# Repacked pair products for the first MLP layer, a two-tile gather ring, and a new interleaving of gather, lookup and MLP steps

A Trainium2 kernel in raw Bass, reviewed for correctness before it was run.

## The reference

~~~python
import numpy as np
import jax
import jax.numpy as jnp
def _softmax(x, axis=-1):
    return jax.nn.softmax(x, axis=axis)
def _gelu(x):
    return jax.nn.gelu(x, approximate=True)
def _silu(x):
    return jax.nn.silu(x)
def _sigmoid(x):
    return jax.nn.sigmoid(x)
def _layernorm(x, axis=-1, eps=1e-05):
    m = jnp.mean(x, axis=axis, keepdims=True)
    v = jnp.var(x, axis=axis, keepdims=True)
    return (x - m) / jnp.sqrt(v + eps)
def _scatter_add(tgt, idx, src, axis=0):
    return tgt.at[idx].add(src)
def _segment_sum(src, seg, n):
    return jax.ops.segment_sum(src, seg, n)
kernel_name = 'mk_dlrm_tower_d1_rec_r8_b0b5d6'
def setup_inputs(seed: int=0):
    np.random.seed(seed)
    _w = jnp.asarray
    def _rec_inputs():
        import jax
        import jax.numpy as jnp
        _tk = jax.random.key(seed)
        dense_ctx = jax.random.normal(jax.random.fold_in(_tk, 190), (2048, 16), jnp.float32)
        ids = jnp.stack([jax.random.randint(jax.random.fold_in(_tk, 200 + f), (2048,), 0, v, jnp.int32) for f, v in enumerate([1250, 125000, 12500, 1000, 1250, 1000, 1250, 1250, 1250, 1250, 12500, 1250, 1250, 1250, 12500, 12500, 12500, 1000, 12500, 12500, 1250, 1000, 12500, 1250, 1000, 1250, 1250])], axis=1)
        tbl_0 = 0.05 * jax.random.normal(jax.random.fold_in(_tk, 500 + 0), (1250, 128), jnp.float32)
        tbl_1 = 0.05 * jax.random.normal(jax.random.fold_in(_tk, 500 + 1), (125000, 128), jnp.float32)
        tbl_2 = 0.05 * jax.random.normal(jax.random.fold_in(_tk, 500 + 2), (12500, 128), jnp.float32)
        tbl_3 = 0.05 * jax.random.normal(jax.random.fold_in(_tk, 500 + 3), (1000, 128), jnp.float32)
        tbl_4 = 0.05 * jax.random.normal(jax.random.fold_in(_tk, 500 + 4), (1250, 128), jnp.float32)
        tbl_5 = 0.05 * jax.random.normal(jax.random.fold_in(_tk, 500 + 5), (1000, 128), jnp.float32)
        tbl_6 = 0.05 * jax.random.normal(jax.random.fold_in(_tk, 500 + 6), (1250, 128), jnp.float32)
        tbl_7 = 0.05 * jax.random.normal(jax.random.fold_in(_tk, 500 + 7), (1250, 128), jnp.float32)
        tbl_8 = 0.05 * jax.random.normal(jax.random.fold_in(_tk, 500 + 8), (1250, 128), jnp.float32)
        tbl_9 = 0.05 * jax.random.normal(jax.random.fold_in(_tk, 500 + 9), (1250, 128), jnp.float32)
        tbl_10 = 0.05 * jax.random.normal(jax.random.fold_in(_tk, 500 + 10), (12500, 128), jnp.float32)
        tbl_11 = 0.05 * jax.random.normal(jax.random.fold_in(_tk, 500 + 11), (1250, 128), jnp.float32)
        tbl_12 = 0.05 * jax.random.normal(jax.random.fold_in(_tk, 500 + 12), (1250, 128), jnp.float32)
        tbl_13 = 0.05 * jax.random.normal(jax.random.fold_in(_tk, 500 + 13), (1250, 128), jnp.float32)
        tbl_14 = 0.05 * jax.random.normal(jax.random.fold_in(_tk, 500 + 14), (12500, 128), jnp.float32)
        tbl_15 = 0.05 * jax.random.normal(jax.random.fold_in(_tk, 500 + 15), (12500, 128), jnp.float32)
        tbl_16 = 0.05 * jax.random.normal(jax.random.fold_in(_tk, 500 + 16), (12500, 128), jnp.float32)
        tbl_17 = 0.05 * jax.random.normal(jax.random.fold_in(_tk, 500 + 17), (1000, 128), jnp.float32)
        tbl_18 = 0.05 * jax.random.normal(jax.random.fold_in(_tk, 500 + 18), (12500, 128), jnp.float32)
        tbl_19 = 0.05 * jax.random.normal(jax.random.fold_in(_tk, 500 + 19), (12500, 128), jnp.float32)
        tbl_20 = 0.05 * jax.random.normal(jax.random.fold_in(_tk, 500 + 20), (1250, 128), jnp.float32)
        tbl_21 = 0.05 * jax.random.normal(jax.random.fold_in(_tk, 500 + 21), (1000, 128), jnp.float32)
        tbl_22 = 0.05 * jax.random.normal(jax.random.fold_in(_tk, 500 + 22), (12500, 128), jnp.float32)
        tbl_23 = 0.05 * jax.random.normal(jax.random.fold_in(_tk, 500 + 23), (1250, 128), jnp.float32)
        tbl_24 = 0.05 * jax.random.normal(jax.random.fold_in(_tk, 500 + 24), (1000, 128), jnp.float32)
        tbl_25 = 0.05 * jax.random.normal(jax.random.fold_in(_tk, 500 + 25), (1250, 128), jnp.float32)
        tbl_26 = 0.05 * jax.random.normal(jax.random.fold_in(_tk, 500 + 26), (1250, 128), jnp.float32)
        _rk = jax.random.fold_in(_tk, 7)
        W_top1 = 0.0521996 * jax.random.normal(jax.random.fold_in(_tk, 801), (367, 512), jnp.float32)
        W_top2 = 0.0441942 * jax.random.normal(jax.random.fold_in(_tk, 802), (512, 256), jnp.float32)
        W_top3 = 0.0625 * jax.random.normal(jax.random.fold_in(_tk, 803), (256, 1), jnp.float32)
        b_top1 = jnp.zeros((512,), jnp.float32)
        b_top2 = jnp.zeros((256,), jnp.float32)
        return (dense_ctx, ids, tbl_0, tbl_1, tbl_2, tbl_3, tbl_4, tbl_5, tbl_6, tbl_7, tbl_8, tbl_9, tbl_10, tbl_11, tbl_12, tbl_13, tbl_14, tbl_15, tbl_16, tbl_17, tbl_18, tbl_19, tbl_20, tbl_21, tbl_22, tbl_23, tbl_24, tbl_25, tbl_26, W_top1, b_top1, W_top2, b_top2, W_top3)
    dense_ctx, ids, tbl_0, tbl_1, tbl_2, tbl_3, tbl_4, tbl_5, tbl_6, tbl_7, tbl_8, tbl_9, tbl_10, tbl_11, tbl_12, tbl_13, tbl_14, tbl_15, tbl_16, tbl_17, tbl_18, tbl_19, tbl_20, tbl_21, tbl_22, tbl_23, tbl_24, tbl_25, tbl_26, W_top1, b_top1, W_top2, b_top2, W_top3 = _rec_inputs()
    def _L0_rec_setup():
        import jax, jax.numpy as jnp
        import numpy as np
        B, F, D = (2048, 27, 128)
        _TRIL_I, _TRIL_J = np.tril_indices(F, k=-1)
        key = jax.random.key(seed)
        features = jax.random.normal(key, (B, F, D), dtype=jnp.float32)
        return {'features': features}
    _L0_rec_all = _L0_rec_setup()
    _L0_rec_in = {k: v for k, v in _L0_rec_all.items() if k in ()}
    del _L0_rec_all
    return {'dense_ctx': dense_ctx, 'ids': ids, 'tbl_0': tbl_0, 'tbl_1': tbl_1, 'tbl_2': tbl_2, 'tbl_3': tbl_3, 'tbl_4': tbl_4, 'tbl_5': tbl_5, 'tbl_6': tbl_6, 'tbl_7': tbl_7, 'tbl_8': tbl_8, 'tbl_9': tbl_9, 'tbl_10': tbl_10, 'tbl_11': tbl_11, 'tbl_12': tbl_12, 'tbl_13': tbl_13, 'tbl_14': tbl_14, 'tbl_15': tbl_15, 'tbl_16': tbl_16, 'tbl_17': tbl_17, 'tbl_18': tbl_18, 'tbl_19': tbl_19, 'tbl_20': tbl_20, 'tbl_21': tbl_21, 'tbl_22': tbl_22, 'tbl_23': tbl_23, 'tbl_24': tbl_24, 'tbl_25': tbl_25, 'tbl_26': tbl_26, 'W_top1': W_top1, 'b_top1': b_top1, 'W_top2': W_top2, 'b_top2': b_top2, 'W_top3': W_top3}
def reference(dense_ctx, ids, tbl_0, tbl_1, tbl_2, tbl_3, tbl_4, tbl_5, tbl_6, tbl_7, tbl_8, tbl_9, tbl_10, tbl_11, tbl_12, tbl_13, tbl_14, tbl_15, tbl_16, tbl_17, tbl_18, tbl_19, tbl_20, tbl_21, tbl_22, tbl_23, tbl_24, tbl_25, tbl_26, W_top1, b_top1, W_top2, b_top2, W_top3):
    import jax
    import jax.numpy as jnp
    def _L0_rec_ref(features):
        import jax, jax.numpy as jnp
        import numpy as np
        B, F, D = (2048, 27, 128)
        _TRIL_I, _TRIL_J = np.tril_indices(F, k=-1)
        xactions = jnp.einsum('bfd,bgd->bfg', features, features)
        activations = xactions[:, _TRIL_I, _TRIL_J]
        return activations
    e = jnp.stack([tbl_0[ids[:, 0]], tbl_1[ids[:, 1]], tbl_2[ids[:, 2]], tbl_3[ids[:, 3]], tbl_4[ids[:, 4]], tbl_5[ids[:, 5]], tbl_6[ids[:, 6]], tbl_7[ids[:, 7]], tbl_8[ids[:, 8]], tbl_9[ids[:, 9]], tbl_10[ids[:, 10]], tbl_11[ids[:, 11]], tbl_12[ids[:, 12]], tbl_13[ids[:, 13]], tbl_14[ids[:, 14]], tbl_15[ids[:, 15]], tbl_16[ids[:, 16]], tbl_17[ids[:, 17]], tbl_18[ids[:, 18]], tbl_19[ids[:, 19]], tbl_20[ids[:, 20]], tbl_21[ids[:, 21]], tbl_22[ids[:, 22]], tbl_23[ids[:, 23]], tbl_24[ids[:, 24]], tbl_25[ids[:, 25]], tbl_26[ids[:, 26]]], axis=1)
    z = _L0_rec_ref(e)
    z = z.reshape(z.shape[0], -1)
    h = jnp.concatenate([z, dense_ctx], axis=1)
    h = jnp.maximum(h @ W_top1 + b_top1, 0.0)
    h = jnp.maximum(h @ W_top2 + b_top2, 0.0)
    y = h @ W_top3
    return y
_drawn_inputs = setup_inputs
def setup_inputs(seed=0):
    import zlib
    import numpy as np
    out = dict(_drawn_inputs(seed))
    spreads = {'b_top1': (0.0, 0.1), 'b_top2': (0.0, 0.1)}
    factors = {}
    for name, (base, spread) in spreads.items():
        noise = np.random.default_rng([zlib.crc32(name.encode()), seed]).standard_normal(out[name].shape)
        drawn = base * np.exp(spread * noise) if base else spread * noise
        out[name] = jnp.asarray(drawn.astype(out[name].dtype))
    for name, factor in factors.items():
        out[name] = (out[name] * factor).astype(out[name].dtype)
    return out
~~~

## The kernel before

This version passed the check below.

~~~python
from contextlib import ExitStack
import numpy as np
import concourse.bass as bass
from concourse import mybir
F32 = mybir.dt.float32
F32R = mybir.dt.float32r
I32 = mybir.dt.int32
U32 = mybir.dt.uint32
ALU = mybir.AluOpType
ACT = mybir.ActivationFunctionType
P = 128
BATCH = 2048
FEATURES = 27
DIM = 128
DENSE = 16
VOCAB = [1250, 125000, 12500, 1000, 1250, 1000, 1250, 1250, 1250, 1250, 12500, 1250, 1250, 1250,
         12500, 12500, 12500, 1000, 12500, 12500, 1250, 1000, 12500, 1250, 1000, 1250, 1250]
HIDDEN1, HIDDEN2 = 512, 256
N_HOT = 8
HOT = sorted(range(FEATURES), key=lambda f: (VOCAB[f], f))[:N_HOT]
COLD = [f for f in range(FEATURES) if f not in HOT]
N_COLD = len(COLD)
ORDER = COLD + HOT
HOT_ROWS = 125
HOT_CHUNKS = [VOCAB[f] // HOT_ROWS for f in HOT]
MAX_CHUNKS = max(HOT_CHUNKS)
CHUNK_AT = [sum(HOT_CHUNKS[:k]) for k in range(N_HOT)]
ALL_CHUNKS = sum(HOT_CHUNKS)
TILES = BATCH // P
GROUP_TILES = 2
COLS = GROUP_TILES * P
GROUPS = TILES // GROUP_TILES
ROW_RING = 4
HOT_RING = 2
STRIPS = 4
STRIP = COLS // STRIPS
PAIR_COLS = FEATURES - 1
BANK_ROWS = 16
PAIR_BANKS = STRIP // BANK_ROWS
PAIRS = FEATURES * (FEATURES - 1) // 2
IN1 = PAIRS + DENSE
K1 = [P, P, IN1 - 2 * P]
K2 = HIDDEN1 // P
M2 = HIDDEN2 // P
COLD_FILLS = [(t, c, min(4, N_COLD - c)) for t in range(GROUP_TILES) for c in range(0, N_COLD, 4)]
HOT_FILLS = [(k, min(2, N_HOT - k)) for k in range(0, N_HOT, 2)]
N_CF, N_HF = len(COLD_FILLS), len(HOT_FILLS)
TILE_CF = N_CF // GROUP_TILES
FILLS = N_CF + N_HF
FILL_RING = 4 if (2 * FILLS) % 4 == 0 else 3 if (2 * FILLS) % 3 == 0 else 2
LAYER1_AFTER, LAYER2_AFTER = N_HF - 2, N_HF - 1
def pair_pieces():
    for i in range(1, FEATURES):
        at, j = i * (i - 1) // 2, 0
        while j < i:
            n = min(i - j, P - (at + j) % P)
            yield i, j, n, (at + j) // P, (at + j) % P
            j += n
PIECES = list(pair_pieces())
MOVES = 2 * len(PIECES) + 1
def row_order():
    rows = []
    for i in range(1, FEATURES):
        for j in range(i):
            hi, lo = max(ORDER[i], ORDER[j]), min(ORDER[i], ORDER[j])
            rows.append(hi * (hi - 1) // 2 + lo)
    return rows + list(range(PAIRS, IN1))
def wait_count(engine, semaphore, count):
    if not isinstance(count, int) or count > 0:
        engine.wait_ge(semaphore, count)
def build(nc, ids, ids_hot, tables, dense, w1, w2, vectors_dram, out):
    with ExitStack() as ctx:
        def sb(name, shape, dtype=F32):
            return ctx.enter_context(nc.sbuf_tensor(name, shape, dtype))
        def sem(name):
            return ctx.enter_context(nc.semaphore(name))
        ids_sb = sb("ids_sb", [P, TILES * FEATURES], I32)
        index = sb("index", [P, ROW_RING, FEATURES], I32)
        rows = sb("rows", [P, ROW_RING, N_COLD, DIM])
        hot_ids = sb("hot_ids", [P, N_HOT, COLS], I32)
        table_hi = sb("table_hi", [P, ALL_CHUNKS, DIM], F32R)
        table_lo = sb("table_lo", [P, ALL_CHUNKS, DIM], F32R)
        one_hot = sb("one_hot", [P, HOT_RING, MAX_CHUNKS, COLS], F32R)
        row_id_int = sb("row_id_int", [P, 2, MAX_CHUNKS], I32)
        row_id = sb("row_id", [P, 2, MAX_CHUNKS])
        ident = sb("ident", [P, P])
        et = sb("et", [P, COLS, FEATURES])
        pairs = sb("pairs", [P, PAIR_COLS, P])
        zt = sb("zt", [P, len(K1), COLS])
        w1_sb = sb("w1_sb", [P, len(K1), HIDDEN1])
        w2_sb = sb("w2_sb", [P, K2, HIDDEN2])
        vectors = sb("vectors", [P, K2 + 2 * M2])
        b1_sb, b2_sb, w3_sb = vectors[:, 0:K2], vectors[:, K2:K2 + M2], vectors[:, K2 + M2:K2 + 2 * M2]
        h1 = sb("h1", [P, K2, COLS])
        h2 = sb("h2", [P, M2, COLS])
        y_sb = sb("y_sb", [P, TILES])
        raw_all = pairs[:, :, :].rearrange("p a b -> p (a b)")
        raw = [raw_all[:, s * MAX_CHUNKS * DIM:(s + 1) * MAX_CHUNKS * DIM] for s in range(2)]
        fill_ps = [ctx.enter_context(nc.psum_tensor(f"fill_ps{i}", [P, 512], F32)) for i in range(FILL_RING)]
        pair_ps = [ctx.enter_context(nc.psum_tensor(f"pair_ps{i}", [P, 512], F32)) for i in range(2)]
        mlp_ps = [ctx.enter_context(nc.psum_tensor(f"mlp_ps{i}", [P, 512], F32)) for i in range(2)]
        ids_in = sem("ids_in")
        index_ok = sem("index_ok")
        rows_in = [sem(f"rows_in{s}") for s in range(ROW_RING)]
        gather_tick = sem("gather_tick")
        hot_ids_in = [sem(f"hot_ids_in{k}") for k in range(N_HOT)]
        raw_in = [sem(f"raw_in{s}") for s in range(2)]
        hi_made = sem("hi_made")
        lo_made = sem("lo_made")
        hot_made = sem("hot_made")
        hot_used = sem("hot_used")
        consts = sem("consts")
        row_id_ok = sem("row_id_ok")
        cold_full = sem("cold_full")
        fill_moved = sem("fill_moved")
        pair_full = sem("pair_full")
        pair_moved_v = sem("pair_moved_v")
        pair_moved_a = sem("pair_moved_a")
        z_in = sem("z_in")
        w_in = sem("w_in")
        h1_full = sem("h1_full")
        h1_done = sem("h1_done")
        h2_full = sem("h2_full")
        h2_done = sem("h2_done")
        y_full = sem("y_full")
        y_done = sem("y_done")
        stored = sem("stored")
        N_W = len(K1) + 2
        block = ctx.enter_context(nc.Block())
        def periods(engine, period):
            period(0, 0)
            period(0, 1)
            with engine.Fori(1, GROUPS // 2) as turn:
                period(turn, 0)
                period(turn, 1)
        def is_first(turn, h):
            return isinstance(turn, int) and turn == 0 and h == 0
        def mlp_psum(m):
            return mlp_ps[m // 2][:, (m % 2) * COLS:(m % 2 + 1) * COLS]
        def load_hot_ids(engine, i):
            for k in range(N_HOT):
                engine.dma_start(hot_ids[0:HOT_ROWS, k, :],
                                 ids_hot[k:k + 1, bass.ds(i * COLS, COLS)].to_broadcast([HOT_ROWS, COLS])
                                 ).then_inc(hot_ids_in[k], 16)
        def move_pairs(engine, i, half, moved, copy):
            for bank in range(PAIR_BANKS):
                engine.wait_ge(pair_full, i * PAIR_BANKS + bank + 1)
                for b in range(2):
                    s = 2 * half + b
                    frm = pair_ps[bank % 2][32 * s:32 * s + PAIR_COLS, 0:BANK_ROWS * PAIR_COLS].rearrange(
                        "p (r g) -> p g r", r=BANK_ROWS)
                    at = b * STRIP + bank * BANK_ROWS
                    last = copy(pairs[32 * half:32 * half + PAIR_COLS, :, at:at + BANK_ROWS], frm)
                last.then_inc(moved, 1)
        @block.sync
        def _(sp):
            sp.dma_start(ids_sb[:, :], ids.rearrange("(p t) f -> p (t f)", t=TILES)).then_inc(ids_in, 16)
            for k, f in enumerate(HOT):
                wait_count(sp, lo_made, k - 1)
                sp.dma_start(raw[k % 2][0:HOT_ROWS, 0:HOT_CHUNKS[k] * DIM],
                             tables[f].rearrange("(p c) d -> p (c d)", p=HOT_ROWS)).then_inc(raw_in[k % 2], 16)
            def period(turn, h):
                i = 2 * turn + h
                wait_count(sp, h1_full, i)
                sp.dma_start(zt[K1[2] - DENSE:K1[2], 2, :], dense[:, bass.ds(i * COLS, COLS)]).then_inc(z_in, 16)
                sp.wait_ge(pair_moved_v, (i + 1) * PAIR_BANKS)
                sp.wait_ge(pair_moved_a, (i + 1) * PAIR_BANKS)
                for a, j, n, c, row in PIECES:
                    for half in range(2):
                        sp.dma_start(zt[row:row + n, c, half * P:(half + 1) * P],
                                     pairs[32 * half + j:32 * half + j + n, a - 1, :]).then_inc(z_in, 16)
            periods(sp, period)
            sp.wait_ge(y_done, GROUPS)
            sp.dma_start(out.rearrange("(p t) o -> p (t o)", t=TILES), y_sb[:, :]).then_inc(stored, 16)
            sp.wait_ge(stored, 16)
        @block.gpsimd
        def _(pool):
            nc.gpsimd.memset(ident[:, :], 0.0).then_inc(consts, 1)
            nc.gpsimd.iota(row_id_int[:, 0, :], pattern=[[1, MAX_CHUNKS]], base=0,
                           channel_multiplier=min(HOT_CHUNKS)).then_inc(consts, 1)
            nc.gpsimd.iota(row_id_int[:, 1, :], pattern=[[1, MAX_CHUNKS]], base=0,
                           channel_multiplier=MAX_CHUNKS).then_inc(consts, 1)
            pool.wait_ge(consts, 3)
            nc.gpsimd.affine_select(out=ident[:, :], in_=ident[:, :], compare_op=ALU.not_equal, fill=1.0, base=0,
                                    pattern=[[-1, P]], channel_multiplier=1).then_inc(consts, 1)
            pool.wait_ge(ids_in, 16)
            def period(turn, h):
                for t in range(GROUP_TILES):
                    s = h * GROUP_TILES + t
                    tile = turn * ROW_RING + s
                    if not isinstance(turn, int):
                        pool.wait_ge(cold_full, (tile - ROW_RING + 1) * TILE_CF)
                        pool.sem_inc(gather_tick, 1)
                    nc.gpsimd.tensor_copy(index[:, s, :], ids_sb[:, bass.ds(tile * FEATURES, FEATURES)]
                                          ).then_inc(index_ok, 1)
                    pool.wait_ge(index_ok, tile + 1)
                    if not isinstance(turn, int):
                        pool.sem_inc(gather_tick, 1)
                    for c, f in enumerate(COLD):
                        nc.gpsimd.indirect_dma_start(
                            out=rows[:, s, c, :], out_offset=None, in_=tables[f],
                            in_offset=bass.IndirectOffsetOnAxis(ap=index[:, s, f:f + 1].bitcast(U32), axis=0),
                        ).then_inc(rows_in[s], 16)
            periods(pool, period)
        @block.tensor
        def _(pe):
            def fill_bank(turn, h, n):
                wait_count(pe, fill_moved, (2 * turn + h) * FILLS + n + 1 - FILL_RING)
                return fill_ps[(h * FILLS + n) % FILL_RING]
            def transposes(turn, h, n0):
                for j, (t, c0, n) in enumerate(COLD_FILLS):
                    s = h * GROUP_TILES + t
                    if c0 == 0:
                        pe.wait_ge(rows_in[s], (turn + 1) * (16 * N_COLD))
                    bank = fill_bank(turn, h, n0 + j)
                    for c in range(n):
                        last = nc.tensor.transpose(bank[:, c * P:(c + 1) * P], rows[:, s, c0 + c, :], ident[:, :])
                    last.then_inc(cold_full, 1)
            def look_up(turn, h, n0, j):
                k0, n = HOT_FILLS[j]
                bank = fill_bank(turn, h, n0 + j)
                for k in range(k0, k0 + n):
                    if is_first(turn, h):
                        pe.wait_ge(hi_made, k + 1)
                        pe.wait_ge(lo_made, k + 1)
                    pe.wait_ge(hot_made, (2 * turn + h) * N_HOT + k + 1)
                    to = bank[:, (k - k0) * COLS:(k - k0 + 1) * COLS]
                    for c in range(HOT_CHUNKS[k]):
                        hot = one_hot[0:HOT_ROWS, (h * N_HOT + k) % HOT_RING, c, :]
                        nc.tensor.matmul(to, table_hi[0:HOT_ROWS, CHUNK_AT[k] + c, :], hot,
                                         start=(c == 0), stop=False)
                        last = nc.tensor.matmul(to, table_lo[0:HOT_ROWS, CHUNK_AT[k] + c, :], hot,
                                                start=False, stop=(c == HOT_CHUNKS[k] - 1))
                    last.then_inc(hot_used, 1)
            def layer1(i):
                pe.wait_ge(z_in, (i + 1) * (16 * MOVES))
                wait_count(pe, y_done, i)
                for m in range(K2):
                    for c, k in enumerate(K1):
                        last = nc.tensor.matmul(mlp_psum(m), w1_sb[0:k, c, m * P:(m + 1) * P], zt[0:k, c, :],
                                                start=(c == 0), stop=(c == len(K1) - 1))
                last.then_inc(h1_full, 1)
            def layer2(i):
                pe.wait_ge(h1_done, (i + 1) * K2)
                for m in range(M2):
                    for c in range(K2):
                        last = nc.tensor.matmul(mlp_psum(m), w2_sb[:, c, m * P:(m + 1) * P], h1[:, c, :],
                                                start=(c == 0), stop=(c == K2 - 1))
                last.then_inc(h2_full, 1)
            def layer3(i):
                pe.wait_ge(h2_done, (i + 1) * M2)
                for t in range(GROUP_TILES):
                    for c in range(M2):
                        last = nc.tensor.matmul(mlp_ps[1][:, t:t + 1], h2[:, c, t * P:(t + 1) * P],
                                                w3_sb[:, c:c + 1], start=(c == 0), stop=(c == M2 - 1))
                last.then_inc(y_full, 1)
            def all_pairs(i):
                pe.wait_ge(fill_moved, (i + 1) * FILLS)
                for bank in range(PAIR_BANKS):
                    wait_count(pe, pair_moved_v, i * PAIR_BANKS + bank - 1)
                    wait_count(pe, pair_moved_a, i * PAIR_BANKS + bank - 1)
                    for r in range(BANK_ROWS):
                        for strip in range(STRIPS):
                            row = strip * STRIP + bank * BANK_ROWS + r
                            last = nc.tensor.matmul(
                                pair_ps[bank % 2][32 * strip:32 * strip + PAIR_COLS, r * PAIR_COLS:(r + 1) * PAIR_COLS],
                                et[:, row, 0:FEATURES - 1], et[:, row, 1:FEATURES], start=True, stop=True)
                    last.then_inc(pair_full, 1)
            def period(turn, h):
                i = 2 * turn + h
                if is_first(turn, h):
                    for j in range(N_HF):
                        look_up(turn, h, 0, j)
                    transposes(turn, h, N_HF)
                else:
                    transposes(turn, h, 0)
                    for j in range(N_HF):
                        look_up(turn, h, N_CF, j)
                        if j == LAYER1_AFTER:
                            layer1(i - 1)
                        if j == LAYER2_AFTER:
                            layer2(i - 1)
                    layer3(i - 1)
                all_pairs(i)
            pe.wait_ge(consts, 4)
            pe.wait_ge(w_in, 16 * N_W)
            periods(pe, period)
            layer1(GROUPS - 1)
            layer2(GROUPS - 1)
            layer3(GROUPS - 1)
        @block.scalar
        def _(act):
            load_hot_ids(act, 0)
            for c, k in enumerate(K1):
                act.dma_start(w1_sb[0:k, c, :], w1[c * P:c * P + k, :]).then_inc(w_in, 16)
            act.dma_start(w2_sb[:, :, :], w2.rearrange("(c p) n -> p c n", p=P)).then_inc(w_in, 16)
            act.dma_start(vectors[:, :], vectors_dram).then_inc(w_in, 16)
            def bank(h, n):
                return fill_ps[(h * FILLS + n) % FILL_RING]
            def move_cold(turn, h, n0, j):
                t, c0, n = COLD_FILLS[j]
                act.wait_ge(cold_full, (2 * turn + h) * N_CF + j + 1)
                nc.scalar.copy(et[:, t * P:(t + 1) * P, c0:c0 + n].rearrange("p r f -> p f r"),
                               bank(h, n0 + j)[:, 0:n * P].rearrange("p (f r) -> p f r", f=n)).then_inc(fill_moved, 1)
            def move_hot(turn, h, n0, j):
                k0, n = HOT_FILLS[j]
                act.wait_ge(hot_used, (2 * turn + h) * N_HOT + k0 + n)
                f = N_COLD + k0
                nc.scalar.copy(et[:, :, f:f + n].rearrange("p r f -> p f r"),
                               bank(h, n0 + j)[:, 0:n * COLS].rearrange("p (f r) -> p f r", f=n)).then_inc(fill_moved, 1)
            def relu1(i):
                act.wait_ge(h1_full, i + 1)
                for m in range(K2):
                    nc.scalar.activation(h1[:, m, :], mlp_psum(m), ACT.Relu,
                                         bias=b1_sb[:, m:m + 1]).then_inc(h1_done, 1)
            def relu2(i):
                act.wait_ge(h2_full, i + 1)
                for m in range(M2):
                    nc.scalar.activation(h2[:, m, :], mlp_psum(m), ACT.Relu,
                                         bias=b2_sb[:, m:m + 1]).then_inc(h2_done, 1)
            def period(turn, h):
                i = 2 * turn + h
                if is_first(turn, h):
                    for j in range(N_HF):
                        move_hot(turn, h, 0, j)
                    for j in range(N_CF):
                        move_cold(turn, h, N_HF, j)
                else:
                    for j in range(N_CF):
                        move_cold(turn, h, 0, j)
                    for j in range(N_HF):
                        move_hot(turn, h, N_CF, j)
                        if j == LAYER1_AFTER:
                            relu1(i - 1)
                        if j == LAYER2_AFTER:
                            relu2(i - 1)
                act.wait_ge(hot_made, (i + 1) * N_HOT)
                load_hot_ids(act, i + 1)
                wait_count(act, z_in, i * (16 * MOVES))
                move_pairs(act, i, 1, pair_moved_a, nc.scalar.copy)
            act.wait_ge(w_in, 16 * N_W)
            periods(act, period)
            relu1(GROUPS - 1)
            relu2(GROUPS - 1)
        @block.vector
        def _(dve):
            dve.wait_ge(consts, 3)
            nc.vector.tensor_copy(row_id[:, :, :], row_id_int[:, :, :]).then_inc(row_id_ok, 1)
            dve.wait_ge(row_id_ok, 1)
            def cut_table(k):
                c0, c1 = CHUNK_AT[k], CHUNK_AT[k] + HOT_CHUNKS[k]
                dve.wait_ge(raw_in[k % 2], 16 * (k // 2 + 1))
                src = raw[k % 2][0:HOT_ROWS, 0:HOT_CHUNKS[k] * DIM].rearrange("p (c d) -> p c d", d=DIM)
                nc.vector.tensor_copy(table_hi[0:HOT_ROWS, c0:c1, :], src).then_inc(hi_made, 1)
                dve.wait_ge(hi_made, k + 1)
                nc.vector.tensor_tensor(table_lo[0:HOT_ROWS, c0:c1, :], src,
                                        table_hi[0:HOT_ROWS, c0:c1, :].bitcast(F32), ALU.subtract
                                        ).then_inc(lo_made, 1)
            def make_one_hot(turn, h, k):
                n = (2 * turn + h) * N_HOT + k
                dve.wait_ge(hot_ids_in[k], (2 * turn + h + 1) * 16)
                wait_count(dve, hot_used, n + 1 - HOT_RING)
                which = 0 if HOT_CHUNKS[k] == min(HOT_CHUNKS) else 1
                for c in range(HOT_CHUNKS[k]):
                    last = nc.vector.tensor_scalar(one_hot[0:HOT_ROWS, (h * N_HOT + k) % HOT_RING, c, :],
                                                   hot_ids[0:HOT_ROWS, k, :],
                                                   row_id[0:HOT_ROWS, which, c:c + 1], None, ALU.is_equal)
                last.then_inc(hot_made, 1)
            def output(i):
                dve.wait_ge(y_full, i + 1)
                nc.vector.tensor_scalar(y_sb[:, bass.ds(i * GROUP_TILES, GROUP_TILES)], mlp_ps[1][:, 0:GROUP_TILES],
                                        1.0, None, ALU.mult).then_inc(y_done, 1)
            def period(turn, h):
                i = 2 * turn + h
                for k in range(N_HOT):
                    if is_first(turn, h):
                        cut_table(k)
                    make_one_hot(turn, h, k)
                if not is_first(turn, h):
                    output(i - 1)
                wait_count(dve, z_in, i * (16 * MOVES))
                move_pairs(dve, i, 0, pair_moved_v, nc.vector.tensor_copy)
            periods(dve, period)
            output(GROUPS - 1)
            for k in range(N_HOT):
                dve.wait_ge(hot_ids_in[k], (GROUPS + 1) * 16)
def kernel(**inputs):
    import concourse.bacc as bacc
    from concourse.bass_utils import run_bass_kernel_spmd
    nc = bacc.Bacc("TRN2", target_bir_lowering=False, num_devices=1)
    arrays = {}
    def dram(name, array):
        array = np.ascontiguousarray(array)
        arrays[name] = array
        return nc.dram_tensor(name, array.shape, mybir.dt.from_np(array.dtype), kind="ExternalInput").ap()
    def by_tile(columns):
        n = columns.shape[1]
        return columns.reshape(P, TILES, n).transpose(2, 1, 0).reshape(n, BATCH)
    ids_np = np.asarray(inputs["ids"])
    hot_np = by_tile(ids_np[:, HOT])
    hot_np = np.concatenate([hot_np, hot_np[:, :COLS]], axis=1)
    ids = dram("ids_d", ids_np)
    ids_hot = dram("ids_hot_d", hot_np)
    tables = [dram(f"tbl_{f}_d", inputs[f"tbl_{f}"]) for f in range(FEATURES)]
    dense = dram("dense_d", by_tile(np.asarray(inputs["dense_ctx"])))
    w1 = dram("w1_d", np.asarray(inputs["W_top1"])[row_order()])
    w2 = dram("w2_d", inputs["W_top2"])
    vectors = dram("vectors_d", np.concatenate(
        [np.asarray(inputs[name]).reshape(-1, P).T for name in ("b_top1", "b_top2", "W_top3")], axis=1))
    out = nc.dram_tensor("out_d", (BATCH, 1), F32, kind="ExternalOutput").ap()
    build(nc, ids, ids_hot, tables, dense, w1, w2, vectors, out)
    result = run_bass_kernel_spmd(nc, [arrays], core_ids=[0])
    return result.results[0]["out_d"]
~~~

## The change

The change stops unpacking the 351 pair products with many small DMAs. The PSUM evacuation now writes columns 14 to 26 straight into the layer-1 operand `zt` and columns 1 to 13 into `low_cols`. Thirteen DMAs then drop each low column into the free rows under its complementary high column, and the weight rows are reordered and zero-padded on the host to match. The gather ring shrinks from four tiles to two, `zt`, `h1`, `h2` and the raw table staging share one `work` tensor, and one step list drives both the PE and ScalarE order.

~~~diff
--- before.py
+++ after.py
@@ -29,43 +29,43 @@
 TILES = BATCH // P
 GROUP_TILES = 2
 COLS = GROUP_TILES * P
 GROUPS = TILES // GROUP_TILES
-ROW_RING = 4
 HOT_RING = 2
 STRIPS = 4
 STRIP = COLS // STRIPS
 PAIR_COLS = FEATURES - 1
 BANK_ROWS = 16
 PAIR_BANKS = STRIP // BANK_ROWS
+TILE_FILLS = [(c, min(4, N_COLD - c)) for c in range(0, N_COLD, 4)]
+HOT_FILLS = [(k, min(2, N_HOT - k)) for k in range(0, N_HOT, 2)]
+N_TF, N_HF = len(TILE_FILLS), len(HOT_FILLS)
+FILLS = GROUP_TILES * N_TF + N_HF
+FILL_RING = 4 if (2 * FILLS) % 4 == 0 else 3 if (2 * FILLS) % 3 == 0 else 2
+FIRST_ORDER = [("hot", j) for j in range(N_HF)] + [("tile", 0), ("tile", 1)]
+ORDER_OF_STEPS = ([("hot", 0), ("hot", 1), ("tile", 0)] + [("hot", j) for j in range(2, N_HF - 1)]
+                  + [("layer", 1), ("hot", N_HF - 1), ("layer", 2), ("tile", 1), ("layer", 3)])
 PAIRS = FEATURES * (FEATURES - 1) // 2
-IN1 = PAIRS + DENSE
-K1 = [P, P, IN1 - 2 * P]
+HALF = PAIR_COLS // 2
+SIDE = -(-(HALF + 1) // STRIPS)
+K1 = [min(P, 32 * HALF + DENSE - c * P) for c in range(SIDE)]
 K2 = HIDDEN1 // P
 M2 = HIDDEN2 // P
-COLD_FILLS = [(t, c, min(4, N_COLD - c)) for t in range(GROUP_TILES) for c in range(0, N_COLD, 4)]
-HOT_FILLS = [(k, min(2, N_HOT - k)) for k in range(0, N_HOT, 2)]
-N_CF, N_HF = len(COLD_FILLS), len(HOT_FILLS)
-TILE_CF = N_CF // GROUP_TILES
-FILLS = N_CF + N_HF
-FILL_RING = 4 if (2 * FILLS) % 4 == 0 else 3 if (2 * FILLS) % 3 == 0 else 2
-LAYER1_AFTER, LAYER2_AFTER = N_HF - 2, N_HF - 1
-def pair_pieces():
-    for i in range(1, FEATURES):
-        at, j = i * (i - 1) // 2, 0
-        while j < i:
-            n = min(i - j, P - (at + j) % P)
-            yield i, j, n, (at + j) // P, (at + j) % P
-            j += n
-PIECES = list(pair_pieces())
-MOVES = 2 * len(PIECES) + 1
-def row_order():
-    rows = []
-    for i in range(1, FEATURES):
-        for j in range(i):
-            hi, lo = max(ORDER[i], ORDER[j]), min(ORDER[i], ORDER[j])
-            rows.append(hi * (hi - 1) // 2 + lo)
-    return rows + list(range(PAIRS, IN1))
+MOVES = HALF + 1
+def place(i):
+    n = i - 1 if i <= HALF else i - 1 - HALF
+    return n % STRIPS, n // STRIPS
+def contraction_rows():
+    def pair(i, j):
+        hi, lo = max(ORDER[i], ORDER[j]), min(ORDER[i], ORDER[j])
+        return hi * (hi - 1) // 2 + lo
+    rows = [None] * (SIDE * P)
+    for i in range(HALF + 1, FEATURES):
+        strip, chunk = place(i)
+        at, low = chunk * P + 32 * strip, FEATURES - i
+        rows[at:at + FEATURES] = [pair(i, j) for j in range(i)] + [pair(low, j) for j in range(low)]
+    rows[32 * HALF:32 * HALF + DENSE] = range(PAIRS, PAIRS + DENSE)
+    return rows
 def wait_count(engine, semaphore, count):
     if not isinstance(count, int) or count > 0:
         engine.wait_ge(semaphore, count)
 def build(nc, ids, ids_hot, tables, dense, w1, w2, vectors_dram, out):
@@ -74,35 +74,34 @@
             return ctx.enter_context(nc.sbuf_tensor(name, shape, dtype))
         def sem(name):
             return ctx.enter_context(nc.semaphore(name))
         ids_sb = sb("ids_sb", [P, TILES * FEATURES], I32)
-        index = sb("index", [P, ROW_RING, FEATURES], I32)
-        rows = sb("rows", [P, ROW_RING, N_COLD, DIM])
+        index = sb("index", [P, GROUP_TILES, FEATURES], I32)
+        rows = sb("rows", [P, GROUP_TILES, N_COLD, DIM])
         hot_ids = sb("hot_ids", [P, N_HOT, COLS], I32)
         table_hi = sb("table_hi", [P, ALL_CHUNKS, DIM], F32R)
         table_lo = sb("table_lo", [P, ALL_CHUNKS, DIM], F32R)
         one_hot = sb("one_hot", [P, HOT_RING, MAX_CHUNKS, COLS], F32R)
         row_id_int = sb("row_id_int", [P, 2, MAX_CHUNKS], I32)
         row_id = sb("row_id", [P, 2, MAX_CHUNKS])
         ident = sb("ident", [P, P])
         et = sb("et", [P, COLS, FEATURES])
-        pairs = sb("pairs", [P, PAIR_COLS, P])
-        zt = sb("zt", [P, len(K1), COLS])
         w1_sb = sb("w1_sb", [P, len(K1), HIDDEN1])
         w2_sb = sb("w2_sb", [P, K2, HIDDEN2])
         vectors = sb("vectors", [P, K2 + 2 * M2])
         b1_sb, b2_sb, w3_sb = vectors[:, 0:K2], vectors[:, K2:K2 + M2], vectors[:, K2 + M2:K2 + 2 * M2]
-        h1 = sb("h1", [P, K2, COLS])
-        h2 = sb("h2", [P, M2, COLS])
         y_sb = sb("y_sb", [P, TILES])
-        raw_all = pairs[:, :, :].rearrange("p a b -> p (a b)")
-        raw = [raw_all[:, s * MAX_CHUNKS * DIM:(s + 1) * MAX_CHUNKS * DIM] for s in range(2)]
+        work = sb("work", [P, 2 * SIDE + K2 + M2, COLS])
+        low_cols, zt = work[:, 0:SIDE, :], work[:, SIDE:2 * SIDE, :]
+        h1, h2 = work[:, 2 * SIDE:2 * SIDE + K2, :], work[:, 2 * SIDE + K2:, :]
+        work_flat = work[:, :, :].rearrange("p a b -> p (a b)")
+        raw = [work_flat[:, s * MAX_CHUNKS * DIM:(s + 1) * MAX_CHUNKS * DIM] for s in range(2)]
         fill_ps = [ctx.enter_context(nc.psum_tensor(f"fill_ps{i}", [P, 512], F32)) for i in range(FILL_RING)]
         pair_ps = [ctx.enter_context(nc.psum_tensor(f"pair_ps{i}", [P, 512], F32)) for i in range(2)]
         mlp_ps = [ctx.enter_context(nc.psum_tensor(f"mlp_ps{i}", [P, 512], F32)) for i in range(2)]
         ids_in = sem("ids_in")
         index_ok = sem("index_ok")
-        rows_in = [sem(f"rows_in{s}") for s in range(ROW_RING)]
+        rows_in = [sem(f"rows_in{s}") for s in range(GROUP_TILES)]
         gather_tick = sem("gather_tick")
         hot_ids_in = [sem(f"hot_ids_in{k}") for k in range(N_HOT)]
         raw_in = [sem(f"raw_in{s}") for s in range(2)]
         hi_made = sem("hi_made")
@@ -115,8 +114,9 @@
         fill_moved = sem("fill_moved")
         pair_full = sem("pair_full")
         pair_moved_v = sem("pair_moved_v")
         pair_moved_a = sem("pair_moved_a")
+        zt_clear = sem("zt_clear")
         z_in = sem("z_in")
         w_in = sem("w_in")
         h1_full = sem("h1_full")
         h1_done = sem("h1_done")
@@ -124,16 +124,21 @@
         h2_done = sem("h2_done")
         y_full = sem("y_full")
         y_done = sem("y_done")
         stored = sem("stored")
-        N_W = len(K1) + 2
+        N_W = 3
         block = ctx.enter_context(nc.Block())
         def periods(engine, period):
             period(0, 0)
             period(0, 1)
             with engine.Fori(1, GROUPS // 2) as turn:
                 period(turn, 0)
                 period(turn, 1)
+        def steps(turn, h):
+            n = 0
+            for kind, j in FIRST_ORDER if is_first(turn, h) else ORDER_OF_STEPS:
+                yield (kind, j), n
+                n += {"hot": 1, "tile": N_TF, "layer": 0}[kind]
         def is_first(turn, h):
             return isinstance(turn, int) and turn == 0 and h == 0
         def mlp_psum(m):
             return mlp_ps[m // 2][:, (m % 2) * COLS:(m % 2 + 1) * COLS]
@@ -141,17 +146,20 @@
             for k in range(N_HOT):
                 engine.dma_start(hot_ids[0:HOT_ROWS, k, :],
                                  ids_hot[k:k + 1, bass.ds(i * COLS, COLS)].to_broadcast([HOT_ROWS, COLS])
                                  ).then_inc(hot_ids_in[k], 16)
-        def move_pairs(engine, i, half, moved, copy):
+        def move_pairs(engine, i, strips, moved, copy):
+            to = work[:, 0:2 * SIDE, :].rearrange("p (half c) b -> p half c b", half=2)
             for bank in range(PAIR_BANKS):
                 engine.wait_ge(pair_full, i * PAIR_BANKS + bank + 1)
-                for b in range(2):
-                    s = 2 * half + b
+                for s in strips:
                     frm = pair_ps[bank % 2][32 * s:32 * s + PAIR_COLS, 0:BANK_ROWS * PAIR_COLS].rearrange(
-                        "p (r g) -> p g r", r=BANK_ROWS)
-                    at = b * STRIP + bank * BANK_ROWS
-                    last = copy(pairs[32 * half:32 * half + PAIR_COLS, :, at:at + BANK_ROWS], frm)
+                        "p (r half g) -> p half g r", r=BANK_ROWS, half=2)
+                    at = s * STRIP + bank * BANK_ROWS
+                    for q in range(STRIPS):
+                        n = len(range(q, HALF, STRIPS))
+                        last = copy(to[32 * q:32 * q + PAIR_COLS, :, 0:n, at:at + BANK_ROWS],
+                                    frm[:, :, q:HALF:STRIPS, :])
                 last.then_inc(moved, 1)
         @block.sync
         def _(sp):
             sp.dma_start(ids_sb[:, :], ids.rearrange("(p t) f -> p (t f)", t=TILES)).then_inc(ids_in, 16)
@@ -160,16 +168,18 @@
                 sp.dma_start(raw[k % 2][0:HOT_ROWS, 0:HOT_CHUNKS[k] * DIM],
                              tables[f].rearrange("(p c) d -> p (c d)", p=HOT_ROWS)).then_inc(raw_in[k % 2], 16)
             def period(turn, h):
                 i = 2 * turn + h
+                if is_first(turn, h):
+                    sp.wait_ge(zt_clear, 1)
                 wait_count(sp, h1_full, i)
-                sp.dma_start(zt[K1[2] - DENSE:K1[2], 2, :], dense[:, bass.ds(i * COLS, COLS)]).then_inc(z_in, 16)
+                sp.dma_start(zt[32:32 + DENSE, SIDE - 1, :], dense[:, bass.ds(i * COLS, COLS)]).then_inc(z_in, 16)
                 sp.wait_ge(pair_moved_v, (i + 1) * PAIR_BANKS)
                 sp.wait_ge(pair_moved_a, (i + 1) * PAIR_BANKS)
-                for a, j, n, c, row in PIECES:
-                    for half in range(2):
-                        sp.dma_start(zt[row:row + n, c, half * P:(half + 1) * P],
-                                     pairs[32 * half + j:32 * half + j + n, a - 1, :]).then_inc(z_in, 16)
+                for low in range(1, HALF + 1):
+                    (q0, c0), (q1, c1) = place(low), place(FEATURES - low)
+                    sp.dma_start(zt[32 * q1 + FEATURES - low:32 * q1 + FEATURES, c1, :],
+                                 low_cols[32 * q0:32 * q0 + low, c0, :]).then_inc(z_in, 16)
             periods(sp, period)
             sp.wait_ge(y_done, GROUPS)
             sp.dma_start(out.rearrange("(p t) o -> p (t o)", t=TILES), y_sb[:, :]).then_inc(stored, 16)
             sp.wait_ge(stored, 16)
@@ -185,41 +195,40 @@
                                     pattern=[[-1, P]], channel_multiplier=1).then_inc(consts, 1)
             pool.wait_ge(ids_in, 16)
             def period(turn, h):
                 for t in range(GROUP_TILES):
-                    s = h * GROUP_TILES + t
-                    tile = turn * ROW_RING + s
+                    i = 2 * turn + h
+                    tile = i * GROUP_TILES + t
+                    if not is_first(turn, h):
+                        pool.wait_ge(cold_full, (i - 1) * (GROUP_TILES * N_TF) + (t + 1) * N_TF)
                     if not isinstance(turn, int):
-                        pool.wait_ge(cold_full, (tile - ROW_RING + 1) * TILE_CF)
                         pool.sem_inc(gather_tick, 1)
-                    nc.gpsimd.tensor_copy(index[:, s, :], ids_sb[:, bass.ds(tile * FEATURES, FEATURES)]
+                    nc.gpsimd.tensor_copy(index[:, t, :], ids_sb[:, bass.ds(tile * FEATURES, FEATURES)]
                                           ).then_inc(index_ok, 1)
                     pool.wait_ge(index_ok, tile + 1)
                     if not isinstance(turn, int):
                         pool.sem_inc(gather_tick, 1)
                     for c, f in enumerate(COLD):
                         nc.gpsimd.indirect_dma_start(
-                            out=rows[:, s, c, :], out_offset=None, in_=tables[f],
-                            in_offset=bass.IndirectOffsetOnAxis(ap=index[:, s, f:f + 1].bitcast(U32), axis=0),
-                        ).then_inc(rows_in[s], 16)
+                            out=rows[:, t, c, :], out_offset=None, in_=tables[f],
+                            in_offset=bass.IndirectOffsetOnAxis(ap=index[:, t, f:f + 1].bitcast(U32), axis=0),
+                        ).then_inc(rows_in[t], 16)
             periods(pool, period)
         @block.tensor
         def _(pe):
             def fill_bank(turn, h, n):
                 wait_count(pe, fill_moved, (2 * turn + h) * FILLS + n + 1 - FILL_RING)
                 return fill_ps[(h * FILLS + n) % FILL_RING]
-            def transposes(turn, h, n0):
-                for j, (t, c0, n) in enumerate(COLD_FILLS):
-                    s = h * GROUP_TILES + t
-                    if c0 == 0:
-                        pe.wait_ge(rows_in[s], (turn + 1) * (16 * N_COLD))
+            def transpose_tile(turn, h, n0, t):
+                pe.wait_ge(rows_in[t], (2 * turn + h + 1) * (16 * N_COLD))
+                for j, (c0, n) in enumerate(TILE_FILLS):
                     bank = fill_bank(turn, h, n0 + j)
                     for c in range(n):
-                        last = nc.tensor.transpose(bank[:, c * P:(c + 1) * P], rows[:, s, c0 + c, :], ident[:, :])
+                        last = nc.tensor.transpose(bank[:, c * P:(c + 1) * P], rows[:, t, c0 + c, :], ident[:, :])
                     last.then_inc(cold_full, 1)
             def look_up(turn, h, n0, j):
                 k0, n = HOT_FILLS[j]
-                bank = fill_bank(turn, h, n0 + j)
+                bank = fill_bank(turn, h, n0)
                 for k in range(k0, k0 + n):
                     if is_first(turn, h):
                         pe.wait_ge(hi_made, k + 1)
                         pe.wait_ge(lo_made, k + 1)
@@ -267,21 +276,15 @@
                                 et[:, row, 0:FEATURES - 1], et[:, row, 1:FEATURES], start=True, stop=True)
                     last.then_inc(pair_full, 1)
             def period(turn, h):
                 i = 2 * turn + h
-                if is_first(turn, h):
-                    for j in range(N_HF):
-                        look_up(turn, h, 0, j)
-                    transposes(turn, h, N_HF)
-                else:
-                    transposes(turn, h, 0)
-                    for j in range(N_HF):
-                        look_up(turn, h, N_CF, j)
-                        if j == LAYER1_AFTER:
-                            layer1(i - 1)
-                        if j == LAYER2_AFTER:
-                            layer2(i - 1)
-                    layer3(i - 1)
+                for (kind, j), n0 in steps(turn, h):
+                    if kind == "hot":
+                        look_up(turn, h, n0, j)
+                    elif kind == "tile":
+                        transpose_tile(turn, h, n0, j)
+                    else:
+                        (layer1, layer2, layer3)[j - 1](i - 1)
                 all_pairs(i)
             pe.wait_ge(consts, 4)
             pe.wait_ge(w_in, 16 * N_W)
             periods(pe, period)
@@ -290,25 +293,25 @@
             layer3(GROUPS - 1)
         @block.scalar
         def _(act):
             load_hot_ids(act, 0)
-            for c, k in enumerate(K1):
-                act.dma_start(w1_sb[0:k, c, :], w1[c * P:c * P + k, :]).then_inc(w_in, 16)
+            act.dma_start(w1_sb[:, :, :], w1.rearrange("(c p) n -> p c n", p=P)).then_inc(w_in, 16)
             act.dma_start(w2_sb[:, :, :], w2.rearrange("(c p) n -> p c n", p=P)).then_inc(w_in, 16)
             act.dma_start(vectors[:, :], vectors_dram).then_inc(w_in, 16)
             def bank(h, n):
                 return fill_ps[(h * FILLS + n) % FILL_RING]
-            def move_cold(turn, h, n0, j):
-                t, c0, n = COLD_FILLS[j]
-                act.wait_ge(cold_full, (2 * turn + h) * N_CF + j + 1)
-                nc.scalar.copy(et[:, t * P:(t + 1) * P, c0:c0 + n].rearrange("p r f -> p f r"),
-                               bank(h, n0 + j)[:, 0:n * P].rearrange("p (f r) -> p f r", f=n)).then_inc(fill_moved, 1)
+            def move_tile(turn, h, n0, t):
+                for j, (c0, n) in enumerate(TILE_FILLS):
+                    act.wait_ge(cold_full, (2 * turn + h) * (GROUP_TILES * N_TF) + t * N_TF + j + 1)
+                    nc.scalar.copy(et[:, t * P:(t + 1) * P, c0:c0 + n].rearrange("p r f -> p f r"),
+                                   bank(h, n0 + j)[:, 0:n * P].rearrange("p (f r) -> p f r", f=n)
+                                   ).then_inc(fill_moved, 1)
             def move_hot(turn, h, n0, j):
                 k0, n = HOT_FILLS[j]
                 act.wait_ge(hot_used, (2 * turn + h) * N_HOT + k0 + n)
-                f = N_COLD + k0
-                nc.scalar.copy(et[:, :, f:f + n].rearrange("p r f -> p f r"),
-                               bank(h, n0 + j)[:, 0:n * COLS].rearrange("p (f r) -> p f r", f=n)).then_inc(fill_moved, 1)
+                nc.scalar.copy(et[:, :, N_COLD + k0:N_COLD + k0 + n].rearrange("p r f -> p f r"),
+                               bank(h, n0)[:, 0:n * COLS].rearrange("p (f r) -> p f r", f=n)
+                               ).then_inc(fill_moved, 1)
             def relu1(i):
                 act.wait_ge(h1_full, i + 1)
                 for m in range(K2):
                     nc.scalar.activation(h1[:, m, :], mlp_psum(m), ACT.Relu,
@@ -319,26 +322,20 @@
                     nc.scalar.activation(h2[:, m, :], mlp_psum(m), ACT.Relu,
                                          bias=b2_sb[:, m:m + 1]).then_inc(h2_done, 1)
             def period(turn, h):
                 i = 2 * turn + h
-                if is_first(turn, h):
-                    for j in range(N_HF):
-                        move_hot(turn, h, 0, j)
-                    for j in range(N_CF):
-                        move_cold(turn, h, N_HF, j)
-                else:
-                    for j in range(N_CF):
-                        move_cold(turn, h, 0, j)
-                    for j in range(N_HF):
-                        move_hot(turn, h, N_CF, j)
-                        if j == LAYER1_AFTER:
-                            relu1(i - 1)
-                        if j == LAYER2_AFTER:
-                            relu2(i - 1)
+                for (kind, j), n0 in steps(turn, h):
+                    if kind == "hot":
+                        move_hot(turn, h, n0, j)
+                    elif kind == "tile":
+                        move_tile(turn, h, n0, j)
+                    elif j < 3:
+                        (relu1, relu2)[j - 1](i - 1)
                 act.wait_ge(hot_made, (i + 1) * N_HOT)
                 load_hot_ids(act, i + 1)
-                wait_count(act, z_in, i * (16 * MOVES))
-                move_pairs(act, i, 1, pair_moved_a, nc.scalar.copy)
+                if is_first(turn, h):
+                    act.wait_ge(zt_clear, 1)
+                move_pairs(act, i, (2, 3), pair_moved_a, nc.scalar.copy)
             act.wait_ge(w_in, 16 * N_W)
             periods(act, period)
             relu1(GROUPS - 1)
             relu2(GROUPS - 1)
@@ -377,10 +374,13 @@
                         cut_table(k)
                     make_one_hot(turn, h, k)
                 if not is_first(turn, h):
                     output(i - 1)
-                wait_count(dve, z_in, i * (16 * MOVES))
-                move_pairs(dve, i, 0, pair_moved_v, nc.vector.tensor_copy)
+                if is_first(turn, h):
+                    dve.wait_ge(lo_made, N_HOT)
+                    nc.vector.memset(zt, 0.0).then_inc(zt_clear, 1)
+                    dve.wait_ge(zt_clear, 1)
+                move_pairs(dve, i, (0, 1), pair_moved_v, nc.vector.tensor_copy)
             periods(dve, period)
             output(GROUPS - 1)
             for k in range(N_HOT):
                 dve.wait_ge(hot_ids_in[k], (GROUPS + 1) * 16)
@@ -402,9 +402,13 @@
     ids = dram("ids_d", ids_np)
     ids_hot = dram("ids_hot_d", hot_np)
     tables = [dram(f"tbl_{f}_d", inputs[f"tbl_{f}"]) for f in range(FEATURES)]
     dense = dram("dense_d", by_tile(np.asarray(inputs["dense_ctx"])))
-    w1 = dram("w1_d", np.asarray(inputs["W_top1"])[row_order()])
+    w1_np = np.zeros((SIDE * P, HIDDEN1), np.float32)
+    for row, source in enumerate(contraction_rows()):
+        if source is not None:
+            w1_np[row] = inputs["W_top1"][source]
+    w1 = dram("w1_d", w1_np)
     w2 = dram("w2_d", inputs["W_top2"])
     vectors = dram("vectors_d", np.concatenate(
         [np.asarray(inputs[name]).reshape(-1, P).T for name in ("b_top1", "b_top2", "W_top3")], axis=1))
     out = nc.dram_tensor("out_d", (BATCH, 1), F32, kind="ExternalOutput").ap()
~~~

## The check

The check is the build for the chip, then a run in the instruction-level simulator with its race detector on. The run must end, and the outputs must be finite and agree with the reference within bounds. The ways it can end:

A. it passes
B. a data race: two accesses to the same memory (SBUF, PSUM or DRAM) that nothing orders, a PSUM bank conflict among them
C. a semaphore race: a wait that different increments can meet, or an increment or clear that is not ordered with a wait and can change what the wait sees
D. deadlock or hang: instructions wait on each other for ever, whether the build finds the cycle, the simulator stops, or the run times out
E. NaN or inf turns up in an output or on the way
F. wrong values: finite, but they differ from the reference by more than the check allows
G. a read of memory that was never written or still holds another tile's data, or an access out of bounds
H. the build refuses the kernel: no space, an operand or instruction that the hardware rules do not allow, or a check of the builder such as low-precision accumulation
I. the chip stops the program with an error

## The review, before the run

**Layout.** `HALF`=13, `SIDE`=4, `K1`=[128,128,128,48].
- In `pair_ps`, partition j and column g hold e_j·e_(g+1). The view `"p (r half g) -> p half g r"` makes half 0 features 1–13 and half 1 features 14–26.
- `frm[:, :, q:HALF:STRIPS, :]` has 4,3,3,3 columns for q=0..3, equal to `n`. Column m goes to strip m%4, chunk m//4, which is `place`.
- High feature i keeps rows 0..i-1. The DMA to `32 * q1 + FEATURES - low` fills rows i..26 with the `low`=27-i products, which is the order in `contraction_rows`.
- Dense sits at row 416, chunk 3, partitions 32–47, as in `zt[32:32 + DENSE, SIDE - 1, :]`. `move_pairs` touches chunk 3 only for q=0, partitions 0–25, so the two do not overlap.
- Rows 27–31 of each strip keep the memset zero and meet zero weights. No NaN reaches layer 1.

**Reuse of `zt` and `low_cols`, the riskiest place.** The old `z_in` waits before `move_pairs` are gone.
- Both movers still wait `pair_full` ≥ 4i+bank+1.
- PE issues `all_pairs(i)` after `layer1(i - 1)`, which waited `z_in` ≥ 224i (14 DMAs × 16).
- So the previous low-column DMAs and the matmul reads of `zt` finish before any overwrite. The old code already relied on the same PE-order argument for `h1` and `index`.
- Layer 1 sees the movers' direct writes because SP waits both `pair_moved` semaphores before issuing the low-column DMAs, whose full count PE awaits.
- The dense DMA waits `h1_full` ≥ i, so `z_in` increments of two groups never mix.
- ScalarE and VectorE now write the same partitions, in columns 128–255 and 0–127. The elements are disjoint. Their PSUM reads stay in separate quadrants, as the Trainium skill's PSUM page asks.

**Raw staging alias.** The two raw slots take 2560 of 3584 elements: `low_cols`, `zt` and half of `h1`. VectorE waits `lo_made` ≥ 8 before the memset. SP, ScalarE and VectorE all wait `zt_clear` before writing. `relu1(0)` comes later in ScalarE's order.

**Gather ring of two.** Group i, tile t waits `cold_full` ≥ 10(i-1)+5(t+1), the last transpose of that slot. PE had already waited `rows_in[t]` ≥ 304i, so both `rows` and `index` are free. Period 1 is static and also waits, since only `is_first` skips it. Increments for the next group cannot start before PE passes the current wait.

**Fill ring.** Both step lists sum to 4+10=14 fills. The ring is 4 and 28%4=0, so `(h * FILLS + n) % FILL_RING` equals the global fill index mod 4. PE and ScalarE walk the same list. `et` is overwritten only after a `hot_used` or `cold_full` increment issued after the previous `all_pairs`.

**Deadlock.** The period order is hot0, hot1, tile0, hot2, layer1, hot3, layer2, tile1, layer3.
- `layer1(i-1)` needs moves finished by ScalarE and VectorE in the previous period, and `y_done` ≥ i-1 from the previous VectorE period.
- `layer2` needs `relu1`, which ScalarE runs before the hot3 move. `layer3` needs `relu2`, which runs before `move_tile` of tile 1.
- VectorE's `output(i-1)` follows all eight one-hots, so PE's lookups never wait on it. No cycle was found.

**Other checks.**
- `w_in`: three DMAs, wait 48. The tail layers use `z_in` = 1792 = 8×224.
- SBUF is about 177 KB per partition, below the usable 208 KiB. PSUM is 4+2+2 = 8 banks.
- The copies have a partition dim plus three free dims, with matching shapes [26,2,n,16].
- fp32 data throughout the pair products and the MLP. The sum only gains zero terms and a new order.

**Least trusted.** First is the strided slice of a PSUM view with an uneven stop (13 by 4). Next is the interleaved column writes by two engines, should the detector compare bounding ranges rather than elements. Neither is contradicted by the code.

Chances: A 86%, B 4%, C 1%, D 2%, E 1%, F 2%, G 1%, H 3%, I 0%.
Forecast: A.

## The result

The version passed the check.

## An earlier try

An earlier version of this change gave wrong values:

~~~text
output 0 (2048, 1): relative error 2.685e-01 (under 2e-2 is asked for); farthest at (1165, 0): 0.13562701642513275 for 0.023312726989388466
~~~

From that version to this one:

~~~diff
--- before.py
+++ after.py
@@ -53,7 +53,7 @@
 MOVES = HALF + 1
 def place(i):
     n = i - 1 if i <= HALF else i - 1 - HALF
-    return n % STRIPS, n // STRIPS + (SIDE if i <= HALF else 0)
+    return n % STRIPS, n // STRIPS
 def contraction_rows():
     def pair(i, j):
         hi, lo = max(ORDER[i], ORDER[j]), min(ORDER[i], ORDER[j])
@@ -91,7 +91,8 @@
         b1_sb, b2_sb, w3_sb = vectors[:, 0:K2], vectors[:, K2:K2 + M2], vectors[:, K2 + M2:K2 + 2 * M2]
         y_sb = sb("y_sb", [P, TILES])
         work = sb("work", [P, 2 * SIDE + K2 + M2, COLS])
-        zt, h1, h2 = work[:, 0:2 * SIDE, :], work[:, 2 * SIDE:2 * SIDE + K2, :], work[:, 2 * SIDE + K2:, :]
+        low_cols, zt = work[:, 0:SIDE, :], work[:, SIDE:2 * SIDE, :]
+        h1, h2 = work[:, 2 * SIDE:2 * SIDE + K2, :], work[:, 2 * SIDE + K2:, :]
         work_flat = work[:, :, :].rearrange("p a b -> p (a b)")
         raw = [work_flat[:, s * MAX_CHUNKS * DIM:(s + 1) * MAX_CHUNKS * DIM] for s in range(2)]
         fill_ps = [ctx.enter_context(nc.psum_tensor(f"fill_ps{i}", [P, 512], F32)) for i in range(FILL_RING)]
@@ -147,7 +148,7 @@
                                  ids_hot[k:k + 1, bass.ds(i * COLS, COLS)].to_broadcast([HOT_ROWS, COLS])
                                  ).then_inc(hot_ids_in[k], 16)
         def move_pairs(engine, i, strips, moved, copy):
-            zt_halves = zt.rearrange("p (half c) b -> p half c b", half=2)
+            to = work[:, 0:2 * SIDE, :].rearrange("p (half c) b -> p half c b", half=2)
             for bank in range(PAIR_BANKS):
                 engine.wait_ge(pair_full, i * PAIR_BANKS + bank + 1)
                 for s in strips:
@@ -156,7 +157,7 @@
                     at = s * STRIP + bank * BANK_ROWS
                     for q in range(STRIPS):
                         n = len(range(q, HALF, STRIPS))
-                        last = copy(zt_halves[32 * q:32 * q + PAIR_COLS, :, 0:n, at:at + BANK_ROWS],
+                        last = copy(to[32 * q:32 * q + PAIR_COLS, :, 0:n, at:at + BANK_ROWS],
                                     frm[:, :, q:HALF:STRIPS, :])
                 last.then_inc(moved, 1)
         @block.sync
@@ -177,7 +178,7 @@
                 for low in range(1, HALF + 1):
                     (q0, c0), (q1, c1) = place(low), place(FEATURES - low)
                     sp.dma_start(zt[32 * q1 + FEATURES - low:32 * q1 + FEATURES, c1, :],
-                                 zt[32 * q0:32 * q0 + low, c0, :]).then_inc(z_in, 16)
+                                 low_cols[32 * q0:32 * q0 + low, c0, :]).then_inc(z_in, 16)
             periods(sp, period)
             sp.wait_ge(y_done, GROUPS)
             sp.dma_start(out.rearrange("(p t) o -> p (t o)", t=TILES), y_sb[:, :]).then_inc(stored, 16)
@@ -375,7 +376,8 @@
                 if not is_first(turn, h):
                     output(i - 1)
                 if is_first(turn, h):
-                    nc.vector.memset(zt[:, 0:SIDE, :], 0.0).then_inc(zt_clear, 1)
+                    dve.wait_ge(lo_made, N_HOT)
+                    nc.vector.memset(zt, 0.0).then_inc(zt_clear, 1)
                     dve.wait_ge(zt_clear, 1)
                 move_pairs(dve, i, (0, 1), pair_moved_v, nc.vector.tensor_copy)
             periods(dve, period)
~~~

## Why

**The pair layout, where the earlier try failed.** Three things must agree: where the movers write, what `place` tells the 13 DMAs, and which chunks layer 1 multiplies with the reordered weights.

Now `to` spans chunks 0–7 of `work`. Half 0 (positions 1–13) lands in chunks 0–3, which are `low_cols`. Half 1 (positions 14–26) lands in chunks 4–7, which are `zt`. `place` returns a chunk inside one half, and the DMA takes its source from `low_cols` and its destination from `zt`.

In the earlier try `zt` was `work[:, 0:2 * SIDE, :]`, and the movers wrote half 0 to its chunks 0–3. `place` gave those chunks to the high columns and `+ SIDE` to the low ones. Layer 1 reads chunks 0–3, so the weight row for pair (14, 0), row 0 of chunk 0, met the product of positions 1 and 0. The DMA for low column 13 read chunk 7, which held column 26. Each column stood in the place of the column 13 positions away. All shapes fitted and the values were finite, which agrees with the reported relative error of 2.685e-01.

**Overwriting `zt` and `low_cols` without the old `z_in` waits.** Movers of group i wait `pair_full` ≥ 4i+1. PE runs `all_pairs(i)` after `layer1(i - 1)`, which waited `z_in` ≥ 224i (14 DMAs of 16). So the previous DMAs have landed and the matmul reads are over. Two more waits give the same order: before its movers of group i, ScalarE's `relu1(i - 1)` waits `h1_full` ≥ i and VectorE's `output(i - 1)` waits `y_full` ≥ i, and PE raises both only after `layer1(i - 1)`.

**`z_in` over the trips.** The dense DMA of group i comes after `wait_count(sp, h1_full, i)`, so no increment of group i can help meet layer 1's wait for group i-1. The low-column DMAs come after both `pair_moved` waits. They therefore overwrite the unwanted rows that the movers left, and not the reverse.

**Memset against raw staging.** Before the change, the first write over the raw tables came after `pair_full`, which PE raises only after waiting on all eight `lo_made`. The memset comes earlier than that chain. It covers elements 1024–2047 of `work`, while `raw[1]`, used by the last cut, covers 1280–2559. `dve.wait_ge(lo_made, N_HOT)` replaces the lost order. Without it, no semaphore tells VectorE that the last subtraction has read its source (not run).

**The zero fill.** Rows 27–31 of each strip meet zero weights, but zero times NaN is NaN. Raw tables fill only 125 partitions, so partitions 125–127 of `zt` would never have been written without the memset (not run).

**Gather ring of two.** The wait `(i - 1) * (GROUP_TILES * N_TF) + (t + 1) * N_TF` names the last transpose of the same slot, and the static second period takes it too. Keeping `if not isinstance(turn, int)` for that wait would have let the second period overwrite live rows (not run).

**Fill ring.** Both step lists contain four hot fills and two tiles of five, so 14. PE and ScalarE take `n0` from the same `steps`, and 28 is a multiple of 4.

**Not settled.** The repair of the earlier try changed the layout and added the `lo_made` wait together. The layout mismatch alone gives wrong values, but no run separates the two. Nothing shown measures whether the new order is faster.

## On a chip

No chip run is shown, so the values and the speed on silicon are open. VectorE and ScalarE can read one bank of `pair_ps` at the same time, on partitions 0–57 and 64–121. By the Trainium skill's page "PSUM — Partial Sum Buffer", different quadrants of one bank ran clean when measured, so this overlap rests on that page.

## The review in hindsight

The forecast was right. The deciding steps were the column trace ("Column m goes to strip m%4, chunk m//4, which is `place`") and the PE-order argument for the removed `z_in` waits ("PE issues `all_pairs(i)` after `layer1(i - 1)`, which waited `z_in` ≥ 224i"). The aliasing of raw staging was also closed by the right line, the `lo_made` wait before the memset.

There is one real flaw in the layout part. It shows which positions are in half 0 and half 1, but never traces in which chunks of `work` each half lands, nor that layer 1 reads the half holding the high columns. The paragraph under The change states the result without the line. That is the step on which the earlier try failed with every shape correct. Quoting `to = work[:, 0:2 * SIDE, :]` beside `low_cols, zt = work[:, 0:SIDE, :], work[:, SIDE:2 * SIDE, :]` and layer 1's `zt[0:k, c, :]` would have closed it. The places named as least trusted, the strided slice and the interleaved column writes, raised no complaint.

## What to carry to other kernels

When a change repacks a matmul operand and reorders the weights on the host, follow one named element through the evacuating copy, the later DMA and the weight row, down to the chunk that the matmul reads. In the earlier try a swap of two equal halves kept every shape legal and every value finite, and it was the comparison with the reference that showed it. Do it for one element from each half.
